# Quaternion mixing, then a top-2 mixture of eight experts with residual

A Trainium2 kernel in raw Bass, and a series of changes to it. Each change is traced through the code, then its result is given.

The tensor engine multiplies 16 token tiles by `mix` into two alternating PSUM banks, the vector engine copies them to `x1`, and the sync queue writes them to `x1_rows` and, as the residual, to `out`. The vector, scalar and tensor engines then compute the gate, the top two experts per token, a `table` of 256-row tiles per expert with at least one tile each, and the row indices `slot_idx`. In `expert_tiles` the pool engine gathers rows one tile ahead, the tensor engine transposes them and runs three layers with the scalar engine's Relu between them, the vector engine adds `b3_sb` and scales into `yw`, and the pool engine scatter-adds into `out`. The sync queue refills two slots of `weights` and `b3_sb` as experts finish. Semaphore thresholds, most of them in `expert_tiles` computed from the tile number `g`, order the engines; `y_biased` starts one ahead through a `sem_inc`, and `scattered` starts 32 ahead through a scatter of zeros.

## The inputs

The reference program's inputs, by name, type and shape:

~~~text
x: float32 [2, 1024, 256]
cond_256: float32 [2, 64]
L0_cond_q_right: float32 [4, 64]
L0_cond_spectral_gate: float32 [1, 1, 1, 64]
L1_cond_rms_w: float32 [256]
L1_cond_wg_W: float32 [256, 8]
L1_cond_wg_b: float32 [8]
L1_cond_gg_W: float32 [64, 8]
L1_cond_gg_b: float32 [8]
L1_cond_W1: float32 [8, 256, 512]
L1_cond_b1: float32 [8, 512]
L1_cond_W2: float32 [8, 512, 512]
L1_cond_b2: float32 [8, 512]
L1_cond_W3: float32 [8, 512, 256]
L1_cond_b3: float32 [8, 256]
~~~

## The kernel

This version passes the check below.

~~~python
import concourse.bass as bass
from concourse import mybir
from contextlib import ExitStack
BATCH, SEQ, H, GENRE, EXPERTS, M = 2, 1024, 256, 64, 8, 512
P = 128
TOKENS = BATCH * SEQ
TILES = TOKENS // P
QD = H // 4
TOP = 2
KH, KM = H // P, M // P
WIDE = 2 * P
MAX_TILES = TOKENS * TOP // WIDE + EXPERTS - 1
COLS = 2 * (MAX_TILES + 1)
PICKS = TOP * TILES
PAD_ROWS = 2 * P
ROWS = TOKENS + PAD_ROWS
XW = H + EXPERTS
O_W1, O_W2, O_W3 = 0, KH * M, KH * M + KM * M
O_B1 = O_W3 + KM * H
O_B2 = O_B1 + KM
PACK = O_B2 + KM
SMALL = dict(cond2=2, q=8, lx=16, gain=1, rms=4, wg=4 * EXPERTS)
CONST = dict(ident=P, before=P, ones=P, diag=QD, iota=P, token=TILES, pad=COLS,
             lsign=16, rsign=8, same=8, eps=2)
def columns(widths):
    at, out = 0, {}
    for name, n in widths.items():
        out[name] = (at, at + n)
        at += n
    return out, at
def build(nc, xT, small, cst_in_ap, ctx_in, wpack, b3, out):
    f32, bf16, i32, u32 = mybir.dt.float32, mybir.dt.bfloat16, mybir.dt.int32, mybir.dt.uint32
    ALU = mybir.AluOpType
    ACT = mybir.ActivationFunctionType
    AX = mybir.AxisListType.X
    S, NS = columns(SMALL)
    C, NC_ = columns(CONST)
    ctx = ExitStack()
    with ctx:
        def sb(name, shape, dt=f32):
            return ctx.enter_context(nc.sbuf_tensor(name, shape, dt))
        def sem(name):
            return ctx.enter_context(nc.semaphore(name))
        x1_rows = nc.dram_tensor("x1_rows", [ROWS, H], f32).ap()
        xT_sb = sb("xT_sb", [P, KH, TOKENS])
        small_sb = sb("small_sb", [P, NS])
        cst_sb = sb("cst_sb", [P, NC_])
        ctx_sb = sb("ctx_sb", [GENRE + 2, BATCH * P + EXPERTS])
        weights = sb("weights", [P, 2, PACK])
        b3_sb = sb("b3_sb", [P, 2, H])
        squares = sb("squares", [P, 6])
        norms = sb("norms", [P, 2])
        roots = sb("roots", [P, 2])
        inverse = sb("inverse", [P, 2])
        gain = sb("gain", [P, 2])
        left = sb("left", [P, 16])
        right = sb("right", [P, 8])
        products = sb("products", [P, 2, 4, 4])
        coef = sb("coef", [P, 2, 4])
        gw_rms = sb("gw_rms", [P, 4, EXPERTS])
        gw_prod = sb("gw_prod", [P, 2, EXPERTS, 4])
        mix = sb("mix", [P, KH, XW])
        x1 = sb("x1", [P, TILES, XW])
        sq_junk = sb("sq_junk", [P, 2, H])
        ssum = sb("ssum", [P, TILES])
        rms = sb("rms", [P, TILES])
        rstd = sb("rstd", [P, TILES])
        logit = sb("logit", [P, TILES, EXPERTS])
        shifted = sb("shifted", [P, TILES, EXPERTS])
        top_logit = sb("top_logit", [P, TILES])
        expo = sb("expo", [P, TILES, EXPERTS])
        esum = sb("esum", [P, TILES])
        einv = sb("einv", [P, TILES])
        gatew = sb("gatew", [P, TILES, EXPERTS])
        topw = sb("topw", [P, TILES, 8])
        topi = sb("topi", [P, TILES, 8], u32)
        chosen = sb("chosen", [P, TOP, TILES, EXPERTS])
        mask = sb("mask", [P, TILES, EXPERTS], bf16)
        before_bf = sb("before_bf", [P, P], bf16)
        ones_bf = sb("ones_bf", [P, P], bf16)
        cnt_up = sb("cnt_up", [P, EXPERTS], i32)
        cnt_sh = sb("cnt_sh", [P, EXPERTS], i32)
        ntile = sb("ntile", [P, EXPERTS])
        upto = sb("upto", [P, EXPERTS])
        base = sb("base", [P, EXPERTS])
        table = sb("table", [P, EXPERTS + 1], i32)
        pos = sb("pos", [P, TILES, EXPERTS])
        posm = sb("posm", [P, TOP, TILES, EXPERTS])
        slot_f = sb("slot_f", [P, PICKS])
        slot = sb("slot", [P, PICKS], i32)
        slot_col = sb("slot_col", [P, PICKS], i32)
        slot_row = sb("slot_row", [P, PICKS], i32)
        is_row = sb("is_row", [P, PICKS, P])
        is_col = sb("is_col", [P, PICKS, COLS])
        carried = sb("carried", [P, PICKS, 2 * COLS])
        slot_w = sb("slot_w", [P, COLS])
        slot_tok = sb("slot_tok", [P, COLS])
        pad_row = sb("pad_row", [P, COLS])
        slot_idx = sb("slot_idx", [P, COLS], i32)
        zeros = sb("zeros", [P, PAD_ROWS // P * H])
        gather_idx = sb("gather_idx", [P, 2], i32)
        scatter_idx = sb("scatter_idx", [P, 2], i32)
        xg = sb("xg", [P, 2, H])
        xs = sb("xs", [P, KH, WIDE])
        h1 = sb("h1", [P, KM, WIDE])
        h2 = sb("h2", [P, KM, WIDE])
        y = sb("y", [P, 2, H])
        yw = sb("yw", [P, 2, H])
        def bank(name):
            return ctx.enter_context(nc.psum_tensor(name, [P, 512], f32))
        ps_x = bank("ps_x")
        ps_h1 = [bank("ps_h1a"), bank("ps_h1b")]
        ps_h2 = [bank(f"ps_h2{m}") for m in range(KM)]
        ps_y = bank("ps_y")
        ps_x1 = ps_h1
        ps_rank, ps_ctx, ps_slots = ps_h2[0], ps_h2[1], ps_h2[2]
        def small_c(name):
            return small_sb[:, S[name][0]:S[name][1]]
        def cst(name):
            return cst_sb[:, C[name][0]:C[name][1]]
        small_in = sem("small_in")
        cst_in = sem("cst_in")
        ctx_in_sem = sem("ctx_loaded")
        XCH = 4
        x_in = [sem(f"x_in{n}") for n in range(XCH)]
        w_in = [sem("w_in_even"), sem("w_in_odd")]
        b3_in = [sem("b3_in_even"), sem("b3_in_odd")]
        rows_out = sem("rows_out")
        resid_out = sem("resid_out")
        dve_step = sem("dve_step")
        act_step = sem("act_step")
        norms_ready = sem("norms_ready")
        mix_ready = sem("mix_ready")
        bf_ready = sem("bf_ready")
        ctx_ready = sem("ctx_ready")
        x1_done = sem("x1_done")
        x1_copied = sem("x1_copied")
        ss_ready = sem("ss_ready")
        rms_ready = sem("rms_ready")
        shifted_ready = sem("shifted_ready")
        exp_ready = sem("exp_ready")
        mask_ready = sem("mask_ready")
        rank_done = sem("rank_done")
        table_ready = sem("table_ready")
        onehot_ready = sem("onehot_ready")
        slots_done = sem("slots_done")
        idx_ready = sem("idx_ready")
        zero_ready = sem("zero_ready")
        gidx_ready = sem("gidx_ready")
        gathered = sem("gathered")
        xpose_done = sem("xpose_done")
        xs_ready = sem("xs_ready")
        l1_done = sem("l1_done")
        h1_ready = sem("h1_ready")
        l2_done = sem("l2_done")
        h2_ready = sem("h2_ready")
        l3_done = sem("l3_done")
        y_biased = sem("y_biased")
        y_ready = sem("y_ready")
        sidx_ready = sem("sidx_ready")
        pool_fence = sem("pool_fence")
        scattered = sem("scattered")
        block = ctx.enter_context(nc.Block())
        def expert_tiles(eng, body, head=None):
            with eng.Fori(0, EXPERTS // 2) as pair:
                for par in range(2):
                    e = pair * 2 + par
                    eng.wait_ge(table_ready, 1)
                    if head is not None:
                        head(pair, par)
                    first = eng.value_load(table[0:1, bass.ds(e, 1)], min_val=0, max_val=MAX_TILES - 1)
                    end = eng.value_load(table[0:1, bass.ds(e + 1, 1)], min_val=1, max_val=MAX_TILES)
                    with eng.Fori(first, end) as g:
                        body(g, par)
        @block.sync
        def _(sp):
            sp.dma_start(small_sb[:, :], small).then_inc(small_in, 16)
            sp.dma_start(cst_sb[:, :], cst_in_ap).then_inc(cst_in, 16)
            sp.dma_start(ctx_sb[:, :], ctx_in).then_inc(ctx_in_sem, 16)
            n = TOKENS // XCH
            for c in range(XCH):
                sp.dma_start(xT_sb[:, :, c * n:(c + 1) * n],
                             xT[:, c * n:(c + 1) * n].rearrange("(k p) t -> p k t", p=P)).then_inc(x_in[c], 16)
            for par in range(2):
                sp.dma_start(weights[:, par, :], wpack[par, :, :]).then_inc(w_in[par], 16)
                sp.dma_start(b3_sb[:, par, :], b3[par:par + 1, :].to_broadcast([P, H])).then_inc(b3_in[par], 16)
            sp.wait_ge(zero_ready, 1)
            sp.dma_start(x1_rows[TOKENS:ROWS, :].rearrange("(p a) h -> p (a h)", p=P), zeros[:, :]).then_inc(rows_out, 16)
            sp.dma_start(out[TOKENS:ROWS, :].rearrange("(p a) h -> p (a h)", p=P), zeros[:, :]).then_inc(resid_out, 16)
            q = TILES // XCH
            for c in range(XCH):
                sp.wait_ge(x1_copied, (c + 1) * q)
                for dst, done in ((x1_rows, rows_out), (out, resid_out)):
                    sp.dma_start(dst[c * q * P:(c + 1) * q * P, :].rearrange("(t p) h -> p t h", p=P),
                                 x1[:, c * q:(c + 1) * q, 0:H]).then_inc(done, 16)
            sp.wait_ge(table_ready, 1)
            with sp.Fori(1, EXPERTS // 2) as pair:
                for par in range(2):
                    e = pair * 2 + par
                    through = sp.value_load(table[0:1, bass.ds(e - 1, 1)], min_val=1, max_val=MAX_TILES)
                    sp.wait_ge(y_biased, through + 1)
                    sp.dma_start(weights[:, par, :], wpack[bass.ds(e, 1), :, :].rearrange("o p w -> (o p) w"))\
                        .then_inc(w_in[par], 16)
                    sp.dma_start(b3_sb[:, par, :], b3[bass.ds(e, 1), :].to_broadcast([P, H]))\
                        .then_inc(b3_in[par], 16)
        @block.gpsimd
        def _(pool):
            pool.memset(zeros[:, :], 0.0).then_inc(zero_ready, 1)
            pool.wait_ge(idx_ready, 1)
            def gather(g):
                nc.gpsimd.tensor_copy(gather_idx[:, :], slot_idx[:, bass.ds(g * 2, 2)]).then_inc(gidx_ready, 1)
                pool.wait_ge(rows_out, 16 * (XCH + 1))
                pool.wait_ge(gidx_ready, g + 1)
                pool.sem_inc(pool_fence, 1)
                for k in range(2):
                    nc.gpsimd.indirect_dma_start(
                        out=xg[:, k, :], out_offset=None, in_=x1_rows,
                        in_offset=bass.IndirectOffsetOnAxis(ap=gather_idx[:, k:k + 1].bitcast(u32), axis=0))\
                        .then_inc(gathered, 16)
            gather(0)
            pool.wait_ge(resid_out, 16 * (XCH + 1))
            for k in range(2):
                nc.gpsimd.indirect_dma_start(
                    out=out, out_offset=bass.IndirectOffsetOnAxis(
                        ap=slot_idx[:, COLS - 2 + k:COLS - 1 + k].bitcast(u32), axis=0),
                    in_=zeros[:, 0:H], in_offset=None, compute_op=ALU.add).then_inc(scattered, 16)
            def body(g, par):
                pool.wait_ge(xpose_done, g + 1)
                pool.wait_ge(gathered, g * 32 + 32)
                gather(g + 1)
                pool.wait_ge(scattered, g * 32 + 32)
                nc.gpsimd.tensor_copy(scatter_idx[:, :], slot_idx[:, bass.ds(g * 2, 2)]).then_inc(sidx_ready, 1)
                pool.wait_ge(sidx_ready, g + 1)
                pool.wait_ge(resid_out, 16 * (XCH + 1))
                pool.wait_ge(y_ready, g * 2 + 2)
                pool.sem_inc(pool_fence, 1)
                for k in range(2):
                    nc.gpsimd.indirect_dma_start(
                        out=out, out_offset=bass.IndirectOffsetOnAxis(ap=scatter_idx[:, k:k + 1].bitcast(u32), axis=0),
                        in_=yw[:, k, :], in_offset=None, compute_op=ALU.add).then_inc(scattered, 16)
            expert_tiles(pool, body)
            tiles = pool.value_load(table[0:1, EXPERTS:EXPERTS + 1], min_val=1, max_val=MAX_TILES)
            pool.wait_ge(scattered, tiles * 32 + 32)
            pool.wait_ge(gathered, tiles * 32 + 32)
        @block.scalar
        def _(act):
            act.wait_ge(cst_in, 16)
            act.wait_ge(norms_ready, 1)
            nc.scalar.activation(roots[:, :], norms[:, :], ACT.Sqrt, bias=cst("eps")[:, 0:1]).then_inc(act_step, 1)
            for t in range(TILES):
                act.wait_ge(x1_copied, t + 1)
                if t >= 2:
                    act.wait_ge(ss_ready, t - 1)
                nc.scalar.activation(sq_junk[:, t % 2, :], x1[:, t, 0:H], ACT.Square,
                                     accum_out=ssum[:, t:t + 1]).then_inc(ss_ready, 1)
            act.wait_ge(ss_ready, TILES)
            nc.scalar.activation(rms[:, :], ssum[:, :], ACT.Sqrt, bias=cst("eps")[:, 1:2],
                                 scale=1.0 / H).then_inc(rms_ready, 1)
            act.wait_ge(shifted_ready, 1)
            nc.scalar.activation(expo[:, :, :], shifted[:, :, :], ACT.Exp).then_inc(exp_ready, 1)
            def head(pair, par):
                act.wait_ge(w_in[par], pair * 16 + 16)
            def body(g, par):
                for src, dst, done, ready, off in ((ps_h1, h1, l1_done, h1_ready, O_B1),
                                                   (ps_h2, h2, l2_done, h2_ready, O_B2)):
                    for m in range(KM):
                        act.wait_ge(done, g * KM + (m + 1))
                        nc.scalar.activation(dst[:, m, :], src[m % len(src)][:, 0:WIDE], ACT.Relu,
                                             bias=weights[:, par, off + m:off + m + 1]).then_inc(ready, 1)
            expert_tiles(act, body, head)
        @block.vector
        def _(dve):
            steps = [0]
            def link(ins):
                steps[0] += 1
                ins.then_inc(dve_step, 1)
                dve.wait_ge(dve_step, steps[0])
            V = nc.vector
            dve.wait_ge(small_in, 16)
            link(V.tensor_tensor(squares[:, :], small_sb[:, 0:6], small_sb[:, 0:6], ALU.mult))
            V.tensor_reduce(norms[:, 0:1], squares[:, 0:2], AX, ALU.add)
            V.tensor_reduce(norms[:, 1:2], squares[:, 2:6], AX, ALU.add).then_inc(norms_ready, 1)
            dve.wait_ge(cst_in, 16)
            link(V.tensor_tensor(left[:, :], small_c("lx"), cst("lsign"), ALU.mult))
            link(V.tensor_tensor(right[:, :], small_c("q"), cst("rsign"), ALU.mult))
            link(V.tensor_tensor(
                products[:, :, :, :],
                left[:, :].rearrange("p (a i k) -> p a i k", a=1, i=4).to_broadcast([P, 2, 4, 4]),
                right[:, :].rearrange("p (b a k) -> p b a k", b=2, a=1).to_broadcast([P, 2, 4, 4]), ALU.mult))
            link(V.tensor_reduce(coef[:, :, :], products[:, :, :, :], AX, ALU.add))
            dve.wait_ge(act_step, 1)
            link(V.reciprocal(inverse[:, :], roots[:, :]))
            link(V.tensor_tensor(gain[:, 0:1], inverse[:, 0:1], inverse[:, 1:2], ALU.mult))
            link(V.tensor_tensor(gain[:, 1:2], gain[:, 0:1], small_c("gain"), ALU.mult))
            link(V.scalar_tensor_tensor(coef[:, :, :], coef[:, :, :], gain[:, 1:2],
                                        cst("same").rearrange("p (b i) -> p b i", b=2), ALU.mult, ALU.add))
            link(V.tensor_tensor(
                mix[:, :, 0:H].rearrange("p b (i d) -> p b i d", i=4),
                cst("diag").rearrange("p (a c d) -> p a c d", a=1, c=1).to_broadcast([P, 2, 4, QD]),
                coef[:, :, :].rearrange("p b (i a) -> p b i a", a=1).to_broadcast([P, 2, 4, QD]), ALU.mult))
            link(V.tensor_tensor(gw_rms[:, :, :], small_c("wg").rearrange("p (i e) -> p i e", i=4),
                                 small_c("rms").rearrange("p (i a) -> p i a", a=1).to_broadcast([P, 4, EXPERTS]),
                                 ALU.mult))
            link(V.tensor_tensor(
                gw_prod[:, :, :, :],
                gw_rms[:, :, :].rearrange("p i (a e) -> p a e i", a=1).to_broadcast([P, 2, EXPERTS, 4]),
                coef[:, :, :].rearrange("p b (a i) -> p b a i", a=1).to_broadcast([P, 2, EXPERTS, 4]), ALU.mult))
            V.tensor_reduce(mix[:, :, H:XW], gw_prod[:, :, :, :], AX, ALU.add).then_inc(mix_ready, 1)
            V.tensor_copy(before_bf[:, :], cst("before")).then_inc(bf_ready, 1)
            V.tensor_copy(ones_bf[:, :], cst("ones")).then_inc(bf_ready, 1)
            for t in range(TILES):
                dve.wait_ge(x1_done, t + 1)
                V.tensor_copy(x1[:, t, :], ps_x1[t % 2][:, 0:XW]).then_inc(x1_copied, 1)
            dve.wait_ge(x1_copied, TILES)
            dve.wait_ge(rms_ready, 1)
            link(V.reciprocal(rstd[:, :], rms[:, :]))
            def over_experts(ap):
                return ap.rearrange("p (t a) -> p t a", a=1).to_broadcast([P, TILES, EXPERTS])
            link(V.tensor_tensor(logit[:, :, :], x1[:, :, H:XW], over_experts(rstd[:, :]), ALU.mult))
            dve.wait_ge(ctx_ready, 1)
            lg = logit[:, :, :].rearrange("p (b t) e -> p b t e", b=BATCH)
            link(V.tensor_tensor(
                lg, lg, ps_ctx[:, 0:BATCH * EXPERTS].rearrange("p (b a e) -> p b a e", b=BATCH, a=1)
                .to_broadcast([P, BATCH, TILES // BATCH, EXPERTS]), ALU.add))
            link(V.tensor_reduce(top_logit[:, :], logit[:, :, :], AX, ALU.max))
            V.tensor_tensor(shifted[:, :, :], logit[:, :, :], over_experts(top_logit[:, :]), ALU.subtract)\
                .then_inc(shifted_ready, 1)
            dve.wait_ge(exp_ready, 1)
            link(V.tensor_reduce(esum[:, :], expo[:, :, :], AX, ALU.add))
            link(V.reciprocal(einv[:, :], esum[:, :]))
            link(V.tensor_tensor(gatew[:, :, :], expo[:, :, :], over_experts(einv[:, :]), ALU.mult))
            for t in range(TILES):
                last = V.max(topw[:, t, :], gatew[:, t, :])
            link(last)
            for t in range(TILES):
                last = V.max_index(topi[:, t, :], topw[:, t, :], gatew[:, t, :])
            link(last)
            iota = cst("iota")
            link(V.tensor_tensor(
                chosen[:, :, :, :],
                iota[:, 0:EXPERTS].rearrange("p (a b e) -> p a b e", a=1, b=1).to_broadcast([P, TOP, TILES, EXPERTS]),
                topi[:, :, 0:TOP].rearrange("p t (k a) -> p k t a", a=1).to_broadcast([P, TOP, TILES, EXPERTS]),
                ALU.is_equal))
            V.tensor_tensor(mask[:, :, :], chosen[:, 0, :, :], chosen[:, 1, :, :], ALU.add).then_inc(mask_ready, 1)
            dve.wait_ge(rank_done, 1)
            link(V.tensor_scalar(cnt_up[:, :], ps_rank[:, TILES * EXPERTS:(TILES + 1) * EXPERTS],
                                 float(WIDE - 1), None, ALU.add))
            link(V.tensor_scalar(cnt_sh[:, :], cnt_up[:, :], 8, None, ALU.logical_shift_right))
            link(V.tensor_scalar(ntile[:, :], cnt_sh[:, :], 1.0, None, ALU.max))
            link(V.tensor_tensor_scan(upto[:, :], cst("ones")[:, 0:EXPERTS], ntile[:, :], 0.0, ALU.mult, ALU.add))
            link(V.tensor_tensor(base[:, :], upto[:, :], ntile[:, :], ALU.subtract))
            V.tensor_copy(table[:, 0:EXPERTS], base[:, :])
            V.tensor_copy(table[:, EXPERTS:EXPERTS + 1], upto[:, EXPERTS - 1:EXPERTS]).then_inc(table_ready, 1)
            link(V.scalar_tensor_tensor(
                pos[:, :, :], base[:, :].rearrange("p (a e) -> p a e", a=1).to_broadcast([P, TILES, EXPERTS]),
                float(WIDE), ps_rank[:, 0:TILES * EXPERTS].rearrange("p (t e) -> p t e", e=EXPERTS),
                ALU.mult, ALU.add))
            link(V.tensor_tensor(
                posm[:, :, :, :], chosen[:, :, :, :],
                pos[:, :, :].rearrange("p (a t) e -> p a t e", a=1).to_broadcast([P, TOP, TILES, EXPERTS]), ALU.mult))
            link(V.tensor_reduce(slot_f[:, :].rearrange("p (k t) -> p k t", k=TOP), posm[:, :, :, :], AX, ALU.add))
            link(V.tensor_copy(slot[:, :], slot_f[:, :]))
            link(V.tensor_scalar(slot_col[:, :], slot[:, :], 7, None, ALU.logical_shift_right))
            link(V.tensor_scalar(slot_row[:, :], slot[:, :], P - 1, None, ALU.bitwise_and))
            link(V.tensor_tensor(
                is_col[:, :, :], iota[:, 0:COLS].rearrange("p (a c) -> p a c", a=1).to_broadcast([P, PICKS, COLS]),
                slot_col[:, :].rearrange("p (n a) -> p n a", a=1).to_broadcast([P, PICKS, COLS]), ALU.is_equal))
            for k in range(TOP):
                n0, n1 = k * TILES, (k + 1) * TILES
                V.tensor_tensor(carried[:, n0:n1, 0:COLS], is_col[:, n0:n1, :],
                                cst("token").rearrange("p (t a) -> p t a", a=1).to_broadcast([P, TILES, COLS]),
                                ALU.mult)
                V.tensor_tensor(carried[:, n0:n1, COLS:2 * COLS], is_col[:, n0:n1, :],
                                topw[:, :, k:k + 1].to_broadcast([P, TILES, COLS]), ALU.mult)
            for n in range(PICKS):
                V.tensor_scalar(is_row[:, n, :], iota, slot_row[:, n:n + 1], None, ALU.is_equal)\
                    .then_inc(onehot_ready, 1)
            dve.wait_ge(slots_done, 1)
            link(V.scalar_tensor_tensor(pad_row[:, :], ps_slots[:, 0:COLS], 0.0, cst("pad"), ALU.is_equal, ALU.mult))
            V.tensor_copy(slot_w[:, :], ps_slots[:, COLS:2 * COLS])
            V.scalar_tensor_tensor(slot_idx[:, :], ps_slots[:, 0:COLS], -1.0, pad_row[:, :], ALU.add, ALU.add)\
                .then_inc(idx_ready, 1)
            def split_x():
                V.tensor_copy(xs[:, :, :], ps_x[:, :].rearrange("p (k s) -> p k s", k=KH)).then_inc(xs_ready, 1)
            dve.sem_inc(y_biased, 1)
            dve.wait_ge(xpose_done, 1)
            split_x()
            def head(pair, par):
                dve.wait_ge(b3_in[par], pair * 16 + 16)
            def body(g, par):
                dve.wait_ge(xpose_done, g + 2)
                split_x()
                dve.wait_ge(l3_done, g + 1)
                V.tensor_tensor(y[:, :, :], ps_y[:, :].rearrange("p (k h) -> p k h", k=2),
                                b3_sb[:, par:par + 1, :].to_broadcast([P, 2, H]), ALU.add).then_inc(y_biased, 1)
                dve.wait_ge(y_biased, g + 2)
                dve.wait_ge(scattered, g * 32 + 32)
                for k in range(2):
                    V.tensor_scalar(yw[:, k, :], y[:, k, :], slot_w[:, bass.ds(g * 2 + k, 1)], None, ALU.mult)\
                        .then_inc(y_ready, 1)
            expert_tiles(dve, body, head)
        @block.tensor
        def _(pe):
            ident = cst("ident")
            pe.wait_ge(cst_in, 16)
            pe.wait_ge(ctx_in_sem, 16)
            for b in range(BATCH):
                last = nc.tensor.matmul(ps_ctx[:, b * EXPERTS:(b + 1) * EXPERTS], ctx_sb[:, b * P:(b + 1) * P],
                                        ctx_sb[:, BATCH * P:BATCH * P + EXPERTS], start=True, stop=True)
            last.then_inc(ctx_ready, 1)
            pe.wait_ge(mix_ready, 1)
            for t in range(TILES):
                if t % (TILES // XCH) == 0:
                    pe.wait_ge(x_in[t // (TILES // XCH)], 16)
                if t >= 2:
                    pe.wait_ge(x1_copied, t - 1)
                for k in range(KH):
                    last = nc.tensor.matmul(ps_x1[t % 2][:, 0:XW], xT_sb[:, k, t * P:(t + 1) * P], mix[:, k, :],
                                            start=(k == 0), stop=(k == KH - 1))
                last.then_inc(x1_done, 1)
            pe.wait_ge(mask_ready, 1)
            pe.wait_ge(bf_ready, 2)
            nc.tensor.matmul(ps_rank[:, 0:TILES * EXPERTS], before_bf[:, :], mask[:, :, :], start=True, stop=False,
                             skip_group_check=True)
            for t in range(TILES):
                last = nc.tensor.matmul(
                    ps_rank[:, (t + 1) * EXPERTS:(TILES + 1) * EXPERTS].rearrange("p (t e) -> p t e", e=EXPERTS),
                    ones_bf[:, :], mask[:, t:t + 1, :].to_broadcast([P, TILES - t, EXPERTS]),
                    start=False, stop=(t == TILES - 1), skip_group_check=True)
            last.then_inc(rank_done, 1)
            for n in range(PICKS):
                pe.wait_ge(onehot_ready, n + 1)
                last = nc.tensor.matmul(ps_slots[:, 0:2 * COLS], is_row[:, n, :], carried[:, n, :],
                                        start=(n == 0), stop=(n == PICKS - 1))
            last.then_inc(slots_done, 1)
            def transpose_x():
                for kb in range(KH):
                    for k in range(2):
                        last = nc.tensor.transpose(ps_x[:, kb * WIDE + k * P:kb * WIDE + (k + 1) * P],
                                                   xg[:, k, kb * P:(kb + 1) * P], ident)
                last.then_inc(xpose_done, 1)
            pe.wait_ge(gathered, 32)
            transpose_x()
            def head(pair, par):
                pe.wait_ge(w_in[par], pair * 16 + 16)
            def body(g, par):
                w = weights[:, par, :]
                pe.wait_ge(xs_ready, g + 1)
                for m in range(KM):
                    if m >= 2:
                        pe.wait_ge(h1_ready, g * KM + (m - 1))
                    for k in range(KH):
                        o = O_W1 + k * M + m * P
                        last = nc.tensor.matmul(ps_h1[m % 2][:, 0:WIDE], w[:, o:o + P], xs[:, k, :],
                                                start=(k == 0), stop=(k == KH - 1))
                    last.then_inc(l1_done, 1)
                half = KM // 2
                for ks, ms in [((k,), range(KM)) for k in range(half)] + [(range(half, KM), (m,)) for m in range(KM)]:
                    for m in ms:
                        for k in ks:
                            if m == 0:
                                pe.wait_ge(h1_ready, g * KM + (k + 1))
                            o = O_W2 + k * M + m * P
                            last = nc.tensor.matmul(ps_h2[m][:, 0:WIDE], w[:, o:o + P], h1[:, k, :],
                                                    start=(k == 0), stop=(k == KM - 1))
                        if ks[-1] == KM - 1:
                            last.then_inc(l2_done, 1)
                pe.wait_ge(gathered, g * 32 + 64)
                transpose_x()
                pe.wait_ge(y_biased, g + 1)
                for k in range(KM):
                    pe.wait_ge(h2_ready, g * KM + (k + 1))
                    for s in range(2):
                        o = O_W3 + k * H
                        last = nc.tensor.matmul(ps_y[:, s * H:(s + 1) * H], h2[:, k, s * P:(s + 1) * P], w[:, o:o + H],
                                                start=(k == 0 and s == 0), stop=(k == KM - 1), skip_group_check=True)
                last.then_inc(l3_done, 1)
            expert_tiles(pe, body, head)
def constants():
    import numpy as np
    S, n = columns(CONST)
    c = np.zeros((P, n), np.float32)
    def put(name, v):
        c[:, S[name][0]:S[name][1]] = v
    p = np.arange(P)
    put("ident", np.eye(P))
    put("before", p[:, None] < p[None, :])
    put("ones", 1.0)
    put("diag", (p[:, None] % QD) == np.arange(QD)[None, :])
    put("iota", p[None, :])
    put("token", np.arange(TILES)[None, :] * P + p[:, None] + 1)
    put("pad", TOKENS + 1 + p[:, None] + P * (np.arange(COLS)[None, :] % 2))
    ls = np.array([[1, -1, -1, -1], [1, 1, -1, 1], [1, 1, 1, -1], [1, -1, 1, 1]])
    rs = np.array([[1, -1, -1, -1], [1, 1, 1, -1], [1, -1, 1, 1], [1, 1, -1, 1]])
    conj = np.array([1, -1, -1, -1])
    put("lsign", ls.reshape(1, 16))
    j = 2 * np.arange(2)[None, :, None] + (p // QD)[:, None, None]
    k = np.arange(4)[None, None, :]
    put("rsign", (rs[k, j] * conj[k ^ j]).reshape(P, 8))
    put("same", (k == j).reshape(P, 8))
    put("eps", np.array([1e-8, 1e-6]))
    return c
def kernel(**inputs):
    import numpy as np
    import concourse.bacc as bacc
    from concourse.bass_utils import run_bass_kernel_spmd
    a = {k: np.asarray(v) for k, v in inputs.items()}
    x, cond = a["x"], a["cond_256"]
    d = np.arange(P) % QD
    half = np.arange(P) // QD
    row = np.minimum(np.arange(4), BATCH - 1)
    i, k = np.arange(4)[:, None], np.arange(4)[None, :]
    j = 2 * np.arange(2)[None, :, None] + half[:, None, None]
    q = a["L0_cond_q_right"][np.arange(4)[None, None, :] ^ j, d[:, None, None]].reshape(P, 8)
    lx = cond[row[i ^ k][None], d[:, None, None]].reshape(P, 16)
    rms = a["L1_cond_rms_w"].reshape(4, QD)[:, d].T
    wg = a["L1_cond_wg_W"].reshape(4, QD, EXPERTS)[:, d].transpose(1, 0, 2).reshape(P, 4 * EXPERTS)
    small = np.concatenate([cond[:, d].T, q, lx, a["L0_cond_spectral_gate"].reshape(QD)[d][:, None], rms, wg], 1)
    ctx = np.ones((GENRE + 2, BATCH * P + EXPERTS), np.float32)
    for b in range(BATCH):
        ctx[:GENRE, b * P:(b + 1) * P] = cond[b][:, None]
    ctx[:GENRE, BATCH * P:] = a["L1_cond_gg_W"]
    ctx[GENRE, BATCH * P:] = a["L1_cond_wg_b"]
    ctx[GENRE + 1, BATCH * P:] = a["L1_cond_gg_b"]
    def blocks(w):
        e, kk, n = w.shape
        return w.reshape(e, kk // P, P, n).transpose(0, 2, 1, 3).reshape(e, P, -1)
    def column(b):
        return b.reshape(EXPERTS, KM, P).transpose(0, 2, 1)
    wpack = np.concatenate([blocks(a["L1_cond_W1"]), blocks(a["L1_cond_W2"]), blocks(a["L1_cond_W3"]),
                            column(a["L1_cond_b1"]), column(a["L1_cond_b2"])], 2)
    arrays = {"xT": x.reshape(TOKENS, H).T, "small": small, "cst": constants(), "ctx": ctx, "wpack": wpack,
              "b3": a["L1_cond_b3"]}
    arrays = {f"in_{n}": np.ascontiguousarray(v) for n, v in arrays.items()}
    nc = bacc.Bacc("TRN2", target_bir_lowering=False, num_devices=1)
    args = [nc.dram_tensor(n, v.shape, mybir.dt.from_np(v.dtype), kind="ExternalInput").ap()
            for n, v in arrays.items()]
    out = nc.dram_tensor("out_rows", (ROWS, H), mybir.dt.float32, kind="ExternalOutput").ap()
    build(nc, *args, out)
    r = run_bass_kernel_spmd(nc, [arrays], core_ids=[0])
    return r.results[0]["out_rows"][:TOKENS].reshape(BATCH, SEQ, H)
~~~

## The check

Each version is built for the chip and then run in the instruction-level simulator with its race detector on. The run must end, and the outputs must be finite and agree with the reference within bounds. A version can fail by a data race (a PSUM bank conflict among them), a semaphore race, a deadlock, NaN or inf, wrong values, a read of memory that it has not written, or a refusal by the build. The simulator fills memory that was never written with NaN and refuses most reads of bytes that still belong to an earlier tile.

## Change 1, to the kernel above

~~~diff
--- before.py
+++ after.py
@@ -382,7 +382,6 @@
                 .then_inc(idx_ready, 1)
             def split_x():
                 V.tensor_copy(xs[:, :, :], ps_x[:, :].rearrange("p (k s) -> p k s", k=KH)).then_inc(xs_ready, 1)
-            dve.sem_inc(y_biased, 1)
             dve.wait_ge(xpose_done, 1)
             split_x()
             def head(pair, par):
@@ -467,7 +466,7 @@
                             last.then_inc(l2_done, 1)
                 pe.wait_ge(gathered, g * 32 + 64)
                 transpose_x()
-                pe.wait_ge(y_biased, g + 1)
+                pe.wait_ge(y_biased, g)
                 for k in range(KM):
                     pe.wait_ge(h2_ready, g * KM + (k + 1))
                     for s in range(2):
~~~

The change removes the increment of `y_biased` that the vector engine made before its loop, and lowers the tensor engine's wait on it from `g + 1` to `g`. Two things are to be checked: whether every other wait on `y_biased`, in the vector `body` and on the sync queue, can be met by the remaining increments, and whether each tile's matmuls into `ps_y` follow the previous tile's read of it.

In the vector `body` the bias add into `y` carries `.then_inc(y_biased, 1)`, now the only increment of that semaphore, so the count is g + 1 after tile g. The next line on that queue is `dve.wait_ge(y_biased, g + 2)`. At g = 0 it asks for 2 with 1 counted, and the next increment is tile 1's bias add, which stands behind this wait. The vector engine waits for itself. On the sync queue `through` is at least 1, because `ntile` is, so `through + 1` is at least 2 and is not met either.

On the tensor engine `pe.wait_ge(y_biased, g)` asks for the adds of tiles 0 to g - 1, which are the reads of `ps_y`, so that order holds.

It does not help. Both writes of `yw` lie behind the vector wait, so the pool engine stays at `pool.wait_ge(y_ready, g * 2 + 2)` with 0 of 2 and never issues `gather(2)`. In tile 1 the tensor engine then stops at `gathered` with 64 of 96. The kernel cannot end.

Verdict: it deadlocks.

Result: the version deadlocked.

~~~text
DeadlockException: Deadlock detected!
simulate(): machine quiescent with 14 timeline(s) still parked — deadlock:
  Core 0: DVE waits for an instruction of its own.
  The program has branches, so an instruction said to be still to come may never run.
  Core 0: DVE is stuck at I-1285 (FusedRegOps, just before kernel.py:398): y_biased (Sem141) is 1 and must be >= 2. DVE I-784 (TensorTensor, kernel.py:393) adds 1 on each pass of its loop, and DVE is stuck in that loop at I-1285; 1 more instruction would add to it.
  Core 0: PL is stuck at I-245 (EventSemaphore, just before kernel.py:238): y_ready (Sem142) is 0 and must be >= 2. DVE I-791 (TensorScalarPtr, kernel.py:398) would add 1, but comes 2 instructions after I-1285, where DVE is stuck; 3 more instructions would add to it.
[cut]
~~~

## Change 2, to the kernel above

~~~diff
--- before.py
+++ after.py
@@ -198,7 +198,7 @@
                 for par in range(2):
                     e = pair * 2 + par
                     through = sp.value_load(table[0:1, bass.ds(e - 1, 1)], min_val=1, max_val=MAX_TILES)
-                    sp.wait_ge(y_biased, through + 1)
+                    sp.wait_ge(y_biased, through)
                     sp.dma_start(weights[:, par, :], wpack[bass.ds(e, 1), :, :].rearrange("o p w -> (o p) w"))\
                         .then_inc(w_in[par], 16)
                     sp.dma_start(b3_sb[:, par, :], b3[bass.ds(e, 1), :].to_broadcast([P, H]))\
@@ -218,17 +218,11 @@
                         in_offset=bass.IndirectOffsetOnAxis(ap=gather_idx[:, k:k + 1].bitcast(u32), axis=0))\
                         .then_inc(gathered, 16)
             gather(0)
-            pool.wait_ge(resid_out, 16 * (XCH + 1))
-            for k in range(2):
-                nc.gpsimd.indirect_dma_start(
-                    out=out, out_offset=bass.IndirectOffsetOnAxis(
-                        ap=slot_idx[:, COLS - 2 + k:COLS - 1 + k].bitcast(u32), axis=0),
-                    in_=zeros[:, 0:H], in_offset=None, compute_op=ALU.add).then_inc(scattered, 16)
             def body(g, par):
                 pool.wait_ge(xpose_done, g + 1)
                 pool.wait_ge(gathered, g * 32 + 32)
                 gather(g + 1)
-                pool.wait_ge(scattered, g * 32 + 32)
+                pool.wait_ge(scattered, g * 32)
                 nc.gpsimd.tensor_copy(scatter_idx[:, :], slot_idx[:, bass.ds(g * 2, 2)]).then_inc(sidx_ready, 1)
                 pool.wait_ge(sidx_ready, g + 1)
                 pool.wait_ge(resid_out, 16 * (XCH + 1))
@@ -240,7 +234,7 @@
                         in_=yw[:, k, :], in_offset=None, compute_op=ALU.add).then_inc(scattered, 16)
             expert_tiles(pool, body)
             tiles = pool.value_load(table[0:1, EXPERTS:EXPERTS + 1], min_val=1, max_val=MAX_TILES)
-            pool.wait_ge(scattered, tiles * 32 + 32)
+            pool.wait_ge(scattered, tiles * 32)
             pool.wait_ge(gathered, tiles * 32 + 32)
         @block.scalar
         def _(act):
@@ -382,7 +376,6 @@
                 .then_inc(idx_ready, 1)
             def split_x():
                 V.tensor_copy(xs[:, :, :], ps_x[:, :].rearrange("p (k s) -> p k s", k=KH)).then_inc(xs_ready, 1)
-            dve.sem_inc(y_biased, 1)
             dve.wait_ge(xpose_done, 1)
             split_x()
             def head(pair, par):
@@ -393,8 +386,8 @@
                 dve.wait_ge(l3_done, g + 1)
                 V.tensor_tensor(y[:, :, :], ps_y[:, :].rearrange("p (k h) -> p k h", k=2),
                                 b3_sb[:, par:par + 1, :].to_broadcast([P, 2, H]), ALU.add).then_inc(y_biased, 1)
-                dve.wait_ge(y_biased, g + 2)
-                dve.wait_ge(scattered, g * 32 + 32)
+                dve.wait_ge(y_biased, g + 1)
+                dve.wait_ge(scattered, g * 32)
                 for k in range(2):
                     V.tensor_scalar(yw[:, k, :], y[:, k, :], slot_w[:, bass.ds(g * 2 + k, 1)], None, ALU.mult)\
                         .then_inc(y_ready, 1)
@@ -467,7 +460,7 @@
                             last.then_inc(l2_done, 1)
                 pe.wait_ge(gathered, g * 32 + 64)
                 transpose_x()
-                pe.wait_ge(y_biased, g + 1)
+                pe.wait_ge(y_biased, g)
                 for k in range(KM):
                     pe.wait_ge(h2_ready, g * KM + (k + 1))
                     for s in range(2):
~~~

The change drops the opening increment of `y_biased` and the opening scatter of `zeros`, and lowers the waits on `y_biased` and `scattered` accordingly. Two things are to be checked: whether each wait on `y_biased` still covers the last reads of `weights`, `b3_sb` and `ps_y` and the write of `y`, and whether each wait on `scattered` still covers the earlier scatters that use `scatter_idx`, `yw` and `out`.

The bias add carries the only increment of `y_biased`, so the count is g + 1 after tile g's add. `dve.wait_ge(y_biased, g + 1)` puts the write of `y` before the two multiplies that read it. `pe.wait_ge(y_biased, g)` covers the adds of tiles 0 to g - 1, the reads of `ps_y`. On the sync queue `through` counts the tiles of experts 0 to e - 2, so the slot's last read of `b3_sb` is done. That add followed `l3_done`, and layer three followed all four `h2_ready` of its tile, so tensor and scalar reads of `weights` are done too.

Two scatters add 32 to `scattered` per tile, and tile g's need `y_ready`. At either wait in tile g at most 32g can have been issued, so `g * 32` means all have landed before `scatter_idx` or `yw` is rewritten and before the next accumulate into `out`. At tile 0 `body` still waits for all 80 of `resid_out`. The dropped scatter only added zeros to padding rows, and `tiles * 32` at the end covers every scatter left.

Verdict: it passes the check.

Result: the version passed the check.

## Change 3, to the kernel above

~~~diff
--- before.py
+++ after.py
@@ -382,7 +382,6 @@
                 .then_inc(idx_ready, 1)
             def split_x():
                 V.tensor_copy(xs[:, :, :], ps_x[:, :].rearrange("p (k s) -> p k s", k=KH)).then_inc(xs_ready, 1)
-            dve.sem_inc(y_biased, 1)
             dve.wait_ge(xpose_done, 1)
             split_x()
             def head(pair, par):
~~~

The change removes the single increment of `y_biased` that the vector engine made before its first `split_x()`, and leaves every wait as it was. Two things are to be checked: whether the tensor engine's wait for `g + 1` on `y_biased` can be met at the first tile, and whether the sync queue's wait for `through + 1` can be met before the weights it loads are needed.

The bias add in the vector `body` now carries the only increment of `y_biased`. In tile 0 the tensor engine finishes layer two and `transpose_x()` and reaches `pe.wait_ge(y_biased, g + 1)`, which asks for 1 with 0 counted. The bias add stands behind `dve.wait_ge(l3_done, g + 1)`, which also asks for 1. `l3_done` is raised by the last layer-three matmul, and that stands after the tensor engine's wait. The tensor engine waits for the add, the vector engine waits for the matmul, and neither moves.

On the sync queue `through` is at least 1, so `sp.wait_ge(y_biased, through + 1)` asks for at least 2 with 0 counted. Experts 0 and 1 were loaded before its loop, so tile 0 does not need this load; the queue is held by the circle and does not cause it.

A second fault lies behind the first. `dve.wait_ge(y_biased, g + 2)` would ask for 2 with 1 counted after tile 0's add, but the vector engine is held earlier, at `l3_done`.

Verdict: it deadlocks.

Result: the version deadlocked.

~~~text
DeadlockException: Deadlock detected!
simulate(): machine quiescent with 7 timeline(s) still parked — deadlock:
  Core 0: PE waits for DVE, DVE waits for PE.
  The program has branches, so an instruction said to be still to come may never run.
  Core 0: PE is stuck at I-1114 (EventSemaphore, just before kernel.py:474): y_biased (Sem141) is 0 and must be >= 1. DVE I-784 (TensorTensor, kernel.py:393) would add 1, but DVE is stuck at it; 1 more instruction would add to it.
  Core 0: DVE is stuck at I-784 (TensorTensor, kernel.py:393): l3_done (Sem140) is 0 and must be >= 1. PE I-1125 (Matmult, kernel.py:474) would add 1, but comes 8 instructions after I-1114, where PE is stuck; 1 more instruction would add to it.
[cut]
~~~

## Change 4, on top of change 2

~~~diff
--- before.py
+++ after.py
@@ -198,7 +198,7 @@
                 for par in range(2):
                     e = pair * 2 + par
                     through = sp.value_load(table[0:1, bass.ds(e - 1, 1)], min_val=1, max_val=MAX_TILES)
-                    sp.wait_ge(y_biased, through)
+                    sp.wait_ge(y_biased, through + 1)
                     sp.dma_start(weights[:, par, :], wpack[bass.ds(e, 1), :, :].rearrange("o p w -> (o p) w"))\
                         .then_inc(w_in[par], 16)
                     sp.dma_start(b3_sb[:, par, :], b3[bass.ds(e, 1), :].to_broadcast([P, H]))\
~~~

The change raises the sync queue's wait on `y_biased`, before it reloads a slot of `weights` and `b3_sb`, from `through` to `through + 1`. Two things are to be checked: whether `y_biased` can reach `through + 1` without the load that this wait holds back, and whether the slot's previous expert has finished reading `weights` and `b3_sb` at that count.

`through` is `table[e - 1]`, the first tile of expert e - 1, and `y_biased` is g + 1 after tile g's bias add. A count of `through + 1` therefore needs the add of expert e - 1's first tile. That tile exists, because `ntile` is at least 1. It reads the other parity's slot, filled before the loop for e = 2 and by the preceding pass on the sync queue for e from 3 to 7. The engines wait on `w_in` and `b3_in` in `head`, once per expert, so nothing up to that add waits for expert e's load. Each load thus depends only on earlier ones, and the count is reached.

The slot's previous expert is e - 2, whose last tile is `through - 1`. Its add read `b3_sb` and raised the count to `through`. That add followed `l3_done`, raised after the tile's last matmul on `weights`, and layer three had waited for all four `h2_ready`, so the scalar engine's bias reads were over. At `through + 1` all of this lies one tile further back, and the reload overwrites nothing still in use.

Verdict: it passes the check.

Result: the version passed the check.
